# A change to a kernel

A Trainium2 kernel in raw Bass. Each change is traced through the code before it is run; then its result is given, and at the end why.

## The inputs

The reference program's inputs, by name, type and shape:

~~~text
x: float32 [4, 256, 256]
ctx_1024: float32 [4, 256, 128]
L0_xattn_in_proj_w: float32 [256, 128]
L0_xattn_conv_w: float32 [256, 4]
L0_xattn_conv_b: float32 [256]
L0_xattn_x_proj_w: float32 [40, 256]
L0_xattn_dt_proj_w: float32 [256, 8]
L0_xattn_dt_proj_b: float32 [256]
L0_xattn_A_log: float32 [256, 16]
L0_xattn_D: float32 [256]
L0_ffn_w1: float32 [1024, 256]
L0_ffn_g1: float32 [256]
L0_ffn_w2: float32 [1024, 256]
L0_ffn_g2: float32 [256]
L0_ffn_w3: float32 [256, 1024]
L0_ffn_g3: float32 [1024]
~~~

## The kernel

This version passes the check below.

~~~python
from contextlib import ExitStack
import numpy as np
import concourse.bass as bass
from concourse import mybir
ALU = mybir.AluOpType
ACT = mybir.ActivationFunctionType
AX = mybir.AxisListType.X
F32 = mybir.dt.float32
BF16 = mybir.dt.bfloat16
P = 128
B, L, DM, DI, DS, DC, DR = 4, 256, 128, 256, 16, 4, 8
D, H = 256, 1024
T = B * L
HALF = T // 2
NE = DI // P
NK = L // P
PAIRS = DS // 2
SPLIT = 3
QUAD = 32
DT_ROW = SPLIT * QUAD
XP = DT_ROW + DR
MAGIC = 12582912.0
LN_EPS, RMS_EPS, AMAX_MIN, QMAX = 1e-5, 1e-8, 1e-4, 127.0
C_CONVW, C_CONVB, C_DTB, C_ALOG, C_D, C_END = 0, 8, 10, 12, 44, 46
BANK_B, BANK_C, BANK_Y, BANK_T, BANK_GATE, BANK_UP, BANK_T2 = 0, 2, 3, 4, 5, 6, 7
def build(nc, params, ctx_t, in_w, xproj_w, dt_w, x, w1, w2, w3, g12, g3, out):
    with ExitStack() as stack:
        def sb(name, shape, dt=F32):
            return stack.enter_context(nc.sbuf_tensor(name, shape, dt))
        def sem(name):
            return stack.enter_context(nc.semaphore(name))
        ps = stack.enter_context(nc.psum_tensor("ps", [P, 8, 512], F32))
        prm = sb("prm", [P, C_END])
        ctx_sb = sb("ctx_sb", [P, T])
        inw = sb("inw", [P, DI])
        xpw = sb("xpw", [P, NE, XP])
        dtw = sb("dtw", [P, DI])
        xin = sb("xin", [P, B, NK, D])
        wraw = sb("wraw", [P, 3, 2048])
        wq = sb("wq", [P, 3, 2048], BF16)
        g12b = sb("g12b", [P, 2, D])
        g3b = sb("g3b", [P, H])
        ident = sb("ident", [P, P])
        eye = sb("eye", [DT_ROW, QUAD], BF16)
        sel = sb("sel", [DT_ROW, QUAD, P], BF16)
        ones = sb("ones", [P, P])
        negm = sb("negm", [P, 1])
        rhalf = sb("rhalf", [P, 8])
        aneg = sb("aneg", [P, NE, DS])
        dhalf = sb("dhalf", [P, NE])
        xc = sb("xc", [P, NE, T])
        tmp = sb("tmp", [P, NE, T])
        u2 = sb("u2", [P, NE, T])
        ex = sb("ex", [P, NE, T])
        lo = sb("lo", [P, NE, T])
        pos = sb("pos", [P, NE, T])
        delta = sb("delta", [P, NE, T])
        du = sb("du", [P, NE, T])
        xd = sb("xd", [XP, T])
        parts = sb("parts", [DT_ROW, T], BF16)
        rest = sb("rest", [DT_ROW, HALF])
        mid = sb("mid", [DT_ROW, HALF], BF16)
        decay = sb("decay", [P, 2, 2, NE, L])
        bu = sb("bu", [P, 2, 2, NE, L])
        state = sb("state", [P, 2, 2, NE, L])
        hc = sb("hc", [P, 2, 2, NE, L])
        crow = sb("crow", [P, 2, 2, L])
        zst = sb("zst", [P, 8, 6])
        zmv = sb("zmv", [P, 8, 2])
        zr = sb("zr", [P, 8])
        zb = sb("zb", [P, 8])
        wsum = sb("wsum", [P, 3])
        ws = sb("ws", [P, 8, 3])
        yd = sb("yd", [P, NE, L])
        x1 = sb("x1", [P, NK, D])
        st = sb("st", [P, NK, 6])
        mv = sb("mv", [P, NK, 2])
        vs = sb("vs", [P, NK])
        rr = sb("rr", [P, NK])
        amax = sb("amax", [P, NK, 2])
        am = sb("am", [P, NK, 2])
        rcp = sb("rcp", [P, NK, 2])
        fq = sb("fq", [P, NK, 2])
        c1 = sb("c1", [P, NK])
        c2 = sb("c2", [P, NK])
        cc = sb("cc", [P, NK])
        ccsq = sb("ccsq", [P, NK])
        xq = sb("xq", [P, NK, 4, P], BF16)
        gt = sb("gt", [P, 2, 512])
        pm = sb("pm", [P, 512])
        hsq = sb("hsq", [P, H], BF16)
        ssq = sb("ssq", [P, NK])
        ms = sb("ms", [P, NK])
        r3 = sb("r3", [P, NK])
        rr3 = sb("rr3", [P, NK])
        amax3 = sb("amax3", [P, NK])
        am3 = sb("am3", [P, NK])
        rcp3 = sb("rcp3", [P, NK])
        f3 = sb("f3", [P, NK])
        so = sb("so", [P, NK])
        hqt = sb("hqt", [P, 8, P], BF16)
        ob = sb("ob", [P, NK, D])
        zhalf = ex[:].rearrange("p e (c l) -> p (e c) l", l=L)
        sz = pos[:].rearrange("p e (c l) -> p (e c) l", l=L)
        tq = xc[:, 0, :].rearrange("p (k g d) -> p k g d", k=NK, g=2)
        hb = tmp
        hg = lo
        names = """ld_params ld_ctx ld_proj ld_x ld_w ld_g consts eye_ready sel_ready proj_done conv_init
        conv_tap u_tanh u_done xdbl_done xd_done split_step split_done dtpre_done abs_done softplus_exp
        relu_done lo_step lo_done ln_done delta_step delta_done du_done alog_exp aneg_done
        zst_done zmv_done zscale_step zscale_done zhalf_done ztanh_done sz_done
        wabs_done wtotal_done ws_step winv_done wln_in wln_done wat_done wtanh_done wq_done
        bcast_b bcast_c decay_done bmul_done scan_done crow_done hc_done y_done
        gate_add gate_done yt_done x1_done st_done mv_done vs_done rr_done centred amax_done am_done
        rcp_done fq_done c1_done cc_step cc_done tq_done tqt_done xq_done ab_done gtanh_done pm_done hid_done
        ssq_done hg_done ms_done r3_done rr3_done amax3_done am3_done rcp3_done f3_done hq_done hqt_ps
        hqt_done o_done out_done""".split()
        s = {n: sem(n) for n in names}
        stored = [sem(f"stored{k}") for k in range(NK)]
        block = stack.enter_context(nc.Block())
        @block.sync
        def _(sp):
            sp.dma_start(prm[:], params).then_inc(s["ld_params"], 16)
            sp.dma_start(inw[:], in_w).then_inc(s["ld_ctx"], 16)
            sp.dma_start(ctx_sb[:], ctx_t).then_inc(s["ld_ctx"], 16)
            sp.dma_start(xpw[:], xproj_w.rearrange("(e p) r -> p e r", p=P)).then_inc(s["ld_proj"], 16)
            sp.dma_start(dtw[DT_ROW:XP, :], dt_w).then_inc(s["ld_proj"], 16)
            for n, w in enumerate((w1, w2, w3)):
                sp.dma_start(wraw[:, n, :].rearrange("p (k o) -> p k o", o=w.shape[1]),
                             w.rearrange("(k p) o -> p k o", p=P)).then_inc(s["ld_w"], 16)
            sp.dma_start(xin[:], x.rearrange("b (k p) d -> p b k d", p=P)).then_inc(s["ld_x"], 16)
            sp.dma_start(g12b[:], g12.partition_broadcast(P)).then_inc(s["ld_g"], 16)
            sp.dma_start(g3b[:], g3.partition_broadcast(P)).then_inc(s["ld_g"], 16)
            for b in range(B):
                for k in range(NK):
                    sp.wait_ge(s["out_done"], NK * b + k + 1)
                    sp.dma_start(out[b, k * P:(k + 1) * P, :], ob[:, k, :]).then_inc(stored[k], 16)
            for k in range(NK):
                sp.wait_ge(stored[k], 16 * B)
        @block.tensor
        def _(pe):
            pe.wait_ge(s["ld_ctx"], 32)
            for h in range(2):
                for e in range(NE):
                    pe.matmul(ps[:, 2 * h + e, :], inw[:, e * P:(e + 1) * P], ctx_sb[:, h * HALF:(h + 1) * HALF],
                              start=True, stop=True).then_inc(s["proj_done"], 1)
            pe.wait_ge(s["ld_proj"], 32)
            for h in range(2):
                pe.wait_ge(s["u_done"], NE * (h + 1))
                for e in range(NE):
                    last = pe.matmul(ps[0:XP, 4 + h, :], xpw[:, e, :], u2[:, e, h * HALF:(h + 1) * HALF],
                                     start=e == 0, stop=e == NE - 1)
                last.then_inc(s["xdbl_done"], 1)
            for h in range(2):
                pe.wait_ge(s["xd_done"], h + 1)
                for e in range(NE):
                    pe.matmul(ps[:, 2 * h + e, :], dtw[DT_ROW:XP, e * P:(e + 1) * P],
                              xd[DT_ROW:XP, h * HALF:(h + 1) * HALF], start=True, stop=True
                              ).then_inc(s["dtpre_done"], 1)
            pe.wait_ge(s["wabs_done"], 3)
            pe.wait_ge(s["consts"], 3)
            pe.matmul(ps[:, 6, 0:3], ones[:], wsum[:], start=True, stop=True).then_inc(s["wtotal_done"], 1)
            def spread_b(g):
                b, j = divmod(g, PAIRS)
                if g >= 2:
                    pe.wait_ge(s["bmul_done"], g - 1)
                for n in range(2):
                    last = pe.matmul(ps[:, BANK_B + g % 2, n * L:(n + 1) * L], sel[:, 2 * j + n, :],
                                     parts[:, b * L:(b + 1) * L], start=True, stop=True)
                last.then_inc(s["bcast_b"], 1)
            def spread_c(g):
                b, j = divmod(g, PAIRS)
                if g >= 1:
                    pe.wait_ge(s["crow_done"], g)
                for n in range(2):
                    last = pe.matmul(ps[:, BANK_C, n * L:(n + 1) * L], sel[:, DS + 2 * j + n, :],
                                     parts[:, b * L:(b + 1) * L], start=True, stop=True)
                last.then_inc(s["bcast_c"], 1)
            def sum_states(g):
                b, j = divmod(g, PAIRS)
                pe.wait_ge(s["hc_done"], g + 1)
                if j == 0 and b:
                    pe.wait_ge(s["gate_add"], b)
                for n in range(2):
                    last = pe.matmul(ps[:, BANK_Y, :], ident[:], hc[:, g % 2, n].rearrange("p e l -> p (e l)"),
                                     start=j == 0 and n == 0, stop=j == PAIRS - 1 and n == 1)
                last.then_inc(s["y_done"], 1)
            def gate_up(b, k, hh):
                m = 2 * (NK * b + k) + hh
                pe.wait_ge(s["xq_done"], NK * b + k + 1)
                if m:
                    pe.wait_ge(s["hid_done"], m)
                for g, bank in ((0, BANK_GATE), (1, BANK_UP)):
                    for kt in range(2):
                        last = pe.matmul(ps[:, bank, :], xq[:, k, 2 * g + kt, :],
                                         wq[:, g, kt * H + hh * 512:kt * H + hh * 512 + 512],
                                         start=kt == 0, stop=kt == 1)
                last.then_inc(s["ab_done"], 1)
            def down(b, k):
                i = NK * b + k
                pe.wait_ge(s["hq_done"], i + 1)
                for r in range(2):
                    pe.wait_ge(s["hqt_done"], 2 * i + r)
                    for c in range(4):
                        at = (4 * r + c) * P
                        last = pe.transpose(ps[:, BANK_T2, c * P:(c + 1) * P], hg[:, k, at:at + P], ident[:])
                    last.then_inc(s["hqt_ps"], 1)
                pe.wait_ge(s["hqt_done"], 2 * i + 2)
                if k:
                    pe.wait_ge(s["out_done"], i)
                for c in range(8):
                    last = pe.matmul(ps[:, BANK_T, 0:D], hqt[:, c, :], wq[:, 2, c * D:(c + 1) * D],
                                     start=c == 0, stop=c == 7)
                last.then_inc(s["o_done"], 1)
            def ffn(b, slot):
                if slot == 0:
                    pe.wait_ge(s["gate_done"], b + 1)
                    if b:
                        pe.wait_ge(s["out_done"], NK * b)
                    for k in range(NK):
                        for e in range(NE):
                            last = pe.transpose(ps[:, BANK_T, k * D + e * P:k * D + (e + 1) * P],
                                                yd[:, e, k * P:(k + 1) * P], ident[:])
                    last.then_inc(s["yt_done"], 1)
                if slot == 2:
                    for k, bank in ((0, BANK_T), (1, BANK_T2)):
                        pe.wait_ge(s["tq_done"], NK * b + k + 1)
                        if k == 0:
                            pe.wait_ge(s["x1_done"], b + 1)
                        elif b:
                            pe.wait_ge(s["hqt_done"], 2 * NK * b)
                        for c in range(4):
                            last = pe.transpose(ps[:, bank, c * P:(c + 1) * P],
                                                tq[:, k, c // 2, (c % 2) * P:(c % 2) * P + P], ident[:])
                        last.then_inc(s["tqt_done"], 1)
                if slot == 3:
                    if b == 0:
                        pe.wait_ge(s["wq_done"], 3)
                    gate_up(b, 0, 0)
                if slot == 4:
                    gate_up(b, 0, 1)
                    gate_up(b, 1, 0)
                if slot == 5:
                    gate_up(b, 1, 1)
                if slot == 6:
                    down(b, 0)
                if slot == 7:
                    down(b, 1)
            pe.wait_ge(s["sel_ready"], 1)
            pe.wait_ge(s["split_done"], 2)
            pe.wait_ge(s["relu_done"], 4)
            for g in range(3):
                if g < 2:
                    spread_b(g)
                    spread_c(g)
                else:
                    spread_b(g)
            for g in range(B * PAIRS):
                b, j = divmod(g, PAIRS)
                if g + 3 < B * PAIRS:
                    spread_b(g + 3)
                if g + 2 < B * PAIRS:
                    spread_c(g + 2)
                sum_states(g)
                if b:
                    ffn(b - 1, j)
            for j in range(PAIRS):
                ffn(B - 1, j)
        @block.scalar
        def _(act):
            act.wait_ge(s["ld_params"], 16)
            act.activation(aneg[:].rearrange("p e n -> p (e n)"), prm[:, C_ALOG:C_D], ACT.Exp
                           ).then_inc(s["alog_exp"], 1)
            for h in range(2):
                for e in range(NE):
                    act.wait_ge(s["proj_done"], 2 * h + e + 1)
                    act.activation(xc[:, e, h * HALF:(h + 1) * HALF], ps[:, 2 * h + e, :], ACT.Identity,
                                   bias=prm[:, C_CONVB + e:C_CONVB + e + 1],
                                   scale=prm[:, C_CONVW + 4 * e + 3:C_CONVW + 4 * e + 4]).then_inc(s["conv_init"], 1)
            for h in range(2):
                for e in range(NE):
                    act.wait_ge(s["conv_tap"], 3 * (2 * h + e + 1))
                    act.activation(tmp[:, e, h * HALF:(h + 1) * HALF], xc[:, e, h * HALF:(h + 1) * HALF],
                                   ACT.Tanh, scale=0.5).then_inc(s["u_tanh"], 1)
            for h in range(2):
                act.wait_ge(s["xdbl_done"], h + 1)
                act.activation(xd[:, h * HALF:(h + 1) * HALF], ps[0:XP, 4 + h, :], ACT.Copy, scale=0.5
                               ).then_inc(s["xd_done"], 1)
            for n in range(3):
                act.wait_ge(s["ld_w"], 48)
                act.activation(wq[:, n, :], wraw[:, n, :], ACT.Abs, accum_out=wsum[:, n:n + 1]
                               ).then_inc(s["wabs_done"], 1)
            act.wait_ge(s["u_done"], 4)
            for i in range(4):
                h, e = divmod(i, 2)
                act.wait_ge(s["dtpre_done"], i + 1)
                half = slice(h * HALF, (h + 1) * HALF)
                act.activation(tmp[:, e, half], ps[:, i, :], ACT.Abs,
                               bias=prm[:, C_DTB + e:C_DTB + e + 1]).then_inc(s["abs_done"], 1)
                act.activation(pos[:, e, half], ps[:, i, :], ACT.Relu,
                               bias=prm[:, C_DTB + e:C_DTB + e + 1]).then_inc(s["relu_done"], 1)
                act.wait_ge(s["abs_done"], i + 1)
                act.activation(ex[:, e, half], tmp[:, e, half], ACT.Exp, scale=-1.0
                               ).then_inc(s["softplus_exp"], 1)
            act.wait_ge(s["softplus_exp"], 4)
            for h in range(2):
                act.activation(tmp[:, :, h * HALF:(h + 1) * HALF], ex[:, :, h * HALF:(h + 1) * HALF], ACT.Ln,
                               bias=1.0).then_inc(s["ln_done"], 1)
            act.wait_ge(s["wln_in"], 1)
            act.activation(ws[:, 4, :], ws[:, 3, :], ACT.Ln).then_inc(s["wln_done"], 1)
            def decays(g):
                b, j = divmod(g, PAIRS)
                if g == 0:
                    act.wait_ge(s["aneg_done"], 1)
                    act.wait_ge(s["consts"], 3)
                if j == 0 and b in (0, 2):
                    act.wait_ge(s["delta_done"], b // 2 + 1)
                if g >= 2:
                    act.wait_ge(s["scan_done"], g - 1)
                for n in range(2):
                    for e in range(NE):
                        last = act.activation(decay[:, g % 2, n, e, 1:L], delta[:, e, b * L + 1:(b + 1) * L],
                                              ACT.Exp, scale=aneg[:, e, 2 * j + n:2 * j + n + 1])
                last.then_inc(s["decay_done"], 1)
            def copy_c(g):
                act.wait_ge(s["bcast_c"], g + 1)
                if g >= 2:
                    act.wait_ge(s["hc_done"], g - 1)
                act.activation(crow[:, g % 2].rearrange("p n l -> p (n l)"), ps[:, BANK_C, :], ACT.Copy
                               ).then_inc(s["crow_done"], 1)
            def gate_tanh(b, k, hh):
                m = 2 * (NK * b + k) + hh
                act.wait_ge(s["ab_done"], m + 1)
                if k == 0 and hh == 0:
                    act.wait_ge(s["c1_done"], b + 1)
                if m >= 2:
                    act.wait_ge(s["pm_done"], m - 1)
                act.activation(gt[:, m % 2, :], ps[:, BANK_GATE, :], ACT.Tanh, scale=c1[:, k:k + 1]
                               ).then_inc(s["gtanh_done"], 1)
            def square(b, k):
                i = NK * b + k
                act.wait_ge(s["hid_done"], 2 * (i + 1))
                if i:
                    act.wait_ge(s["ssq_done"], i)
                if b:
                    act.wait_ge(s["ms_done"], i - 1)
                act.activation(hsq[:], hb[:, k, :], ACT.Square, scale=float(H) ** -0.5,
                               accum_out=ssq[:, k:k + 1]).then_inc(s["ssq_done"], 1)
            def copy_hq(b, k):
                i = NK * b + k
                for r in range(2):
                    act.wait_ge(s["hqt_ps"], 2 * i + r + 1)
                    if i:
                        act.wait_ge(s["o_done"], i)
                    act.activation(hqt[:, 4 * r:4 * r + 4, :].rearrange("p c t -> p (c t)"), ps[:, BANK_T2, :],
                                   ACT.Identity, bias=negm[:, 0:1]).then_inc(s["hqt_done"], 1)
            def ffn(b, slot):
                if slot == 4:
                    for k, bank in ((0, BANK_T), (1, BANK_T2)):
                        act.wait_ge(s["tqt_done"], NK * b + k + 1)
                        if b:
                            act.wait_ge(s["ab_done"], 4 * b)
                        act.activation(xq[:, k].rearrange("p c t -> p (c t)"), ps[:, bank, :], ACT.Identity,
                                       bias=negm[:, 0:1]).then_inc(s["xq_done"], 1)
                    gate_tanh(b, 0, 0)
                if slot == 5:
                    gate_tanh(b, 0, 1)
                    gate_tanh(b, 1, 0)
                if slot == 6:
                    gate_tanh(b, 1, 1)
                    square(b, 0)
                if slot == 7:
                    square(b, 1)
                    copy_hq(b, 0)
                if slot == 8:
                    copy_hq(b, 1)
            for g in range(B * PAIRS):
                b, j = divmod(g, PAIRS)
                decays(g)
                copy_c(g)
                if b == 0:
                    if j == 0:
                        act.wait_ge(s["zscale_done"], 1)
                        act.wait_ge(s["delta_done"], 2)
                    act.activation(sz[:, j, :], xin[:].rearrange("p b k d -> p (b k) d")[:, j, :], ACT.Tanh,
                                   bias=zb[:, j:j + 1], scale=zr[:, j:j + 1]).then_inc(s["ztanh_done"], 1)
                    if 1 <= j <= 3:
                        if j == 1:
                            act.wait_ge(s["winv_done"], 1)
                        act.activation(wraw[:, j - 1, :], wraw[:, j - 1, :], ACT.Tanh,
                                       scale=ws[:, 1, j - 1:j]).then_inc(s["wtanh_done"], 1)
                if b >= 2:
                    ffn(b - 2, j + PAIRS)
                if b:
                    ffn(b - 1, j)
            ffn(B - 2, PAIRS)
            for j in range(PAIRS + 1):
                ffn(B - 1, j)
        @block.gpsimd
        def _(pool):
            pool.memset(ident[:], 0.0).then_inc(s["eye_ready"], 1)
            pool.memset(eye[:], 0.0).then_inc(s["eye_ready"], 1)
            pool.memset(ones[:], 1.0).then_inc(s["consts"], 1)
            pool.memset(decay[:, :, :, :, 0:1], 0.0).then_inc(s["consts"], 1)
            pool.wait_ge(s["eye_ready"], 2)
            pool.affine_select(out=ident[:], in_=ident[:], compare_op=ALU.not_equal, fill=1.0, base=0,
                               pattern=[[-1, P]], channel_multiplier=1).then_inc(s["consts"], 1)
            for q in range(SPLIT):
                pool.wait_ge(s["eye_ready"], 2 + q)
                pool.affine_select(out=eye[:], in_=eye[:], compare_op=ALU.not_equal, fill=1.0,
                                   base=-QUAD * q, pattern=[[-1, QUAD]], channel_multiplier=1
                                   ).then_inc(s["eye_ready"], 1)
            pool.wait_ge(s["eye_ready"], 2 + SPLIT)
            pool.tensor_copy(sel[:], eye[:].unsqueeze(2).broadcast_to([DT_ROW, QUAD, P])
                             ).then_inc(s["sel_ready"], 1)
            pool.wait_ge(s["zmv_done"], 8)
            pool.memset(rhalf[:], -0.5).then_inc(s["zscale_step"], 1)
            pool.tensor_scalar(zr[:], zmv[:, :, 1], LN_EPS, None, ALU.add).then_inc(s["zscale_step"], 1)
            pool.wait_ge(s["zscale_step"], 2)
            pool.tensor_tensor(zb[:], zr[:], rhalf[:], ALU.pow).then_inc(s["zscale_step"], 1)
            pool.wait_ge(s["zscale_step"], 3)
            pool.tensor_scalar(zr[:], zb[:], 0.5, None, ALU.mult).then_inc(s["zscale_step"], 1)
            pool.wait_ge(s["zscale_step"], 4)
            pool.tensor_tensor(zb[:], zr[:], zmv[:, :, 0], ALU.mult).then_inc(s["zscale_step"], 1)
            pool.wait_ge(s["zscale_step"], 5)
            pool.tensor_scalar(zb[:], zb[:], -1.0, None, ALU.mult).then_inc(s["zscale_done"], 1)
            def times_c(g):
                pool.wait_ge(s["scan_done"], g + 1)
                pool.wait_ge(s["crow_done"], g + 1)
                if g >= 2:
                    pool.wait_ge(s["y_done"], g - 1)
                pool.tensor_tensor(hc[:, g % 2], state[:, g % 2],
                                   crow[:, g % 2].unsqueeze(2).broadcast_to([P, 2, NE, L]), ALU.mult
                                   ).then_inc(s["hc_done"], 1)
            def hidden_g(b, k):
                i = NK * b + k
                pool.wait_ge(s["hid_done"], 2 * (i + 1))
                if b:
                    pool.wait_ge(s["hqt_ps"], 2 * (i - 1))
                pool.tensor_tensor(hg[:, k, :], hb[:, k, :], g3b[:], ALU.mult).then_inc(s["hg_done"], 1)
            def hidden_rms(b, k):
                i = NK * b + k
                kk = slice(k, k + 1)
                pool.wait_ge(s["ssq_done"], i + 1)
                pool.wait_ge(s["cc_done"], b + 1)
                pool.tensor_scalar(ms[:, kk], ssq[:, kk], ccsq[:, kk], RMS_EPS, ALU.mult, ALU.add
                                   ).then_inc(s["ms_done"], 1)
                pool.wait_ge(s["ms_done"], i + 1)
                pool.tensor_tensor(r3[:, kk], ms[:, kk], rhalf[:, 0:1], ALU.pow).then_inc(s["r3_done"], 1)
                pool.wait_ge(s["r3_done"], i + 1)
                pool.tensor_tensor(rr3[:, kk], r3[:, kk], cc[:, kk], ALU.mult).then_inc(s["rr3_done"], 1)
            def ffn(b, slot):
                if slot == 1:
                    pool.wait_ge(s["mv_done"], b + 1)
                    pool.tensor_scalar(vs[:], mv[:, :, 1], 1.0 + RMS_EPS, LN_EPS * RMS_EPS, ALU.mult, ALU.add
                                       ).then_inc(s["vs_done"], 1)
                    pool.wait_ge(s["vs_done"], b + 1)
                    pool.tensor_tensor(rr[:], vs[:], rhalf[:, 0:NK], ALU.pow).then_inc(s["rr_done"], 1)
                if slot == 2:
                    pool.wait_ge(s["c1_done"], b + 1)
                    if b == 0:
                        pool.wait_ge(s["wat_done"], 1)
                    pool.tensor_scalar(c2[:], am[:, :, 1], ws[:, 7, 1:2], None, ALU.mult).then_inc(s["cc_step"], 1)
                    pool.wait_ge(s["cc_step"], 2 * b + 1)
                    pool.tensor_tensor(cc[:], c1[:], c2[:], ALU.mult).then_inc(s["cc_step"], 1)
                    pool.wait_ge(s["cc_step"], 2 * b + 2)
                    pool.tensor_tensor(ccsq[:], cc[:], cc[:], ALU.mult).then_inc(s["cc_done"], 1)
                if slot == 5:
                    hidden_g(b, 0)
                    hidden_rms(b, 0)
                if slot == 6:
                    hidden_g(b, 1)
                    hidden_rms(b, 1)
            for g in range(B * PAIRS):
                b, j = divmod(g, PAIRS)
                times_c(g)
                if b == 0:
                    if j == 0:
                        pool.wait_ge(s["delta_done"], 2)
                        pool.wait_ge(s["zscale_done"], 1)
                    pool.tensor_scalar(zhalf[:, j, :], xin[:].rearrange("p b k d -> p (b k) d")[:, j, :],
                                       zr[:, j:j + 1], zb[:, j:j + 1], ALU.mult, ALU.add
                                       ).then_inc(s["zhalf_done"], 1)
                if b:
                    ffn(b - 1, j)
            for j in range(PAIRS):
                ffn(B - 1, j)
        @block.vector
        def _(dve):
            for i in range(4):
                h, e = divmod(i, 2)
                dve.wait_ge(s["conv_init"], i + 1)
                acc = xc[:, e, h * HALF:(h + 1) * HALF].rearrange("p (b l) -> p b l", l=L)
                src = ps[:, i, :].rearrange("p (b l) -> p b l", l=L)
                for back in range(1, DC):
                    w = C_CONVW + DC * e + DC - 1 - back
                    if back > 1:
                        dve.wait_ge(s["conv_tap"], 3 * i + back - 1)
                    dve.scalar_tensor_tensor(out=acc[:, :, back:L], in0=src[:, :, 0:L - back],
                                             scalar=prm[:, w:w + 1], in1=acc[:, :, back:L], op0=ALU.mult,
                                             op1=ALU.add).then_inc(s["conv_tap"], 1)
            for i in range(4):
                h, e = divmod(i, 2)
                half = slice(h * HALF, (h + 1) * HALF)
                dve.wait_ge(s["u_tanh"], i + 1)
                dve.scalar_tensor_tensor(out=u2[:, e, half], in0=tmp[:, e, half], scalar=1.0,
                                         in1=xc[:, e, half], op0=ALU.add, op1=ALU.mult).then_inc(s["u_done"], 1)
            dve.wait_ge(s["alog_exp"], 1)
            dve.tensor_scalar(aneg[:], aneg[:], -1.0, None, ALU.mult).then_inc(s["aneg_done"], 1)
            dve.tensor_scalar(dhalf[:], prm[:, C_D:C_END], 0.5, None, ALU.mult)
            dve.memset(negm[:], -MAGIC)
            for h in range(2):
                half = slice(h * HALF, (h + 1) * HALF)
                dve.wait_ge(s["xd_done"], h + 1)
                dve.tensor_copy(parts[:, half], xd[0:DT_ROW, half]).then_inc(s["split_step"], 1)
                dve.wait_ge(s["split_step"], 4 * h + 1)
                dve.tensor_tensor(rest[:], xd[0:DT_ROW, half], parts[:, half], ALU.subtract
                                  ).then_inc(s["split_step"], 1)
                dve.wait_ge(s["split_step"], 4 * h + 2)
                dve.tensor_copy(mid[:], rest[:]).then_inc(s["split_step"], 1)
                dve.wait_ge(s["split_step"], 4 * h + 3)
                dve.tensor_copy(parts[QUAD:2 * QUAD, half], mid[QUAD:2 * QUAD, :]).then_inc(s["split_step"], 1)
                dve.tensor_tensor(parts[2 * QUAD:3 * QUAD, half], rest[2 * QUAD:3 * QUAD, :],
                                  mid[2 * QUAD:3 * QUAD, :], ALU.subtract).then_inc(s["split_done"], 1)
                dve.wait_ge(s["split_done"], h + 1)
            dve.wait_ge(s["ld_x"], 16)
            rows = xin[:].rearrange("p b k d -> p (b k) d")
            for i in range(8):
                dve.bn_stats(zst[:, i, :], rows[:, i, :]).then_inc(s["zst_done"], 1)
            for i in range(8):
                dve.wait_ge(s["zst_done"], i + 1)
                dve.bn_aggr(zmv[:, i, :], zst[:, i, :]).then_inc(s["zmv_done"], 1)
            for i in range(4):
                h, e = divmod(i, 2)
                half = slice(h * HALF, (h + 1) * HALF)
                dve.wait_ge(s["softplus_exp"], i + 1)
                dve.tensor_scalar(lo[:, e, half], ex[:, e, half], 1.0, None, ALU.add).then_inc(s["lo_step"], 1)
                dve.wait_ge(s["lo_step"], i + 1)
                dve.scalar_tensor_tensor(out=lo[:, e, half], in0=lo[:, e, half], scalar=-1.0,
                                         in1=ex[:, e, half], op0=ALU.add, op1=ALU.subtract
                                         ).then_inc(s["lo_done"], 1)
            dve.wait_ge(s["wtotal_done"], 1)
            dve.tensor_scalar(ws[:, 0, :], ps[:, 6, 0:3], 1.0 / (H * D), None, ALU.mult).then_inc(s["ws_step"], 1)
            dve.wait_ge(s["ws_step"], 1)
            dve.tensor_scalar(ws[:, 5, :], ws[:, 0, :], RMS_EPS, None, ALU.add).then_inc(s["ws_step"], 1)
            dve.tensor_scalar(ws[:, 2, :], ws[:, 0, :], -1.0, 1.0, ALU.mult, ALU.add).then_inc(s["ws_step"], 1)
            dve.wait_ge(s["ws_step"], 3)
            dve.reciprocal(ws[:, 1, :], ws[:, 5, :]).then_inc(s["winv_done"], 1)
            dve.reciprocal(ws[:, 6, :], ws[:, 2, :]).then_inc(s["ws_step"], 1)
            dve.wait_ge(s["ws_step"], 4)
            dve.scalar_tensor_tensor(out=ws[:, 2, :], in0=ws[:, 0, :], scalar=2.0, in1=ws[:, 6, :],
                                     op0=ALU.mult, op1=ALU.mult).then_inc(s["ws_step"], 1)
            dve.wait_ge(s["ws_step"], 5)
            dve.tensor_scalar(ws[:, 3, :], ws[:, 2, :], 1.0, None, ALU.add).then_inc(s["wln_in"], 1)
            dve.wait_ge(s["wln_in"], 1)
            dve.scalar_tensor_tensor(out=ws[:, 5, :], in0=ws[:, 3, :], scalar=-1.0, in1=ws[:, 2, :],
                                     op0=ALU.add, op1=ALU.subtract).then_inc(s["ws_step"], 1)
            dve.reciprocal(ws[:, 6, :], ws[:, 3, :]).then_inc(s["ws_step"], 1)
            dve.wait_ge(s["ws_step"], 7)
            dve.tensor_tensor(ws[:, 5, :], ws[:, 5, :], ws[:, 6, :], ALU.mult).then_inc(s["ws_step"], 1)
            for h in range(2):
                half = slice(h * HALF, (h + 1) * HALF)
                dve.wait_ge(s["ln_done"], h + 1)
                dve.wait_ge(s["lo_done"], 2 * (h + 1))
                dve.tensor_tensor(lo[:, :, half], tmp[:, :, half], lo[:, :, half], ALU.subtract
                                  ).then_inc(s["delta_step"], 1)
                dve.wait_ge(s["delta_step"], h + 1)
                dve.wait_ge(s["relu_done"], 2 * (h + 1))
                dve.tensor_tensor(delta[:, :, half], lo[:, :, half], pos[:, :, half], ALU.add
                                  ).then_inc(s["delta_done"], 1)
                dve.wait_ge(s["delta_done"], h + 1)
                dve.scalar_tensor_tensor(out=du[:, :, half], in0=u2[:, :, half], scalar=0.5,
                                         in1=delta[:, :, half], op0=ALU.mult, op1=ALU.mult
                                         ).then_inc(s["du_done"], 1)
            dve.wait_ge(s["wln_done"], 1)
            dve.wait_ge(s["ws_step"], 8)
            dve.tensor_tensor(ws[:, 6, :], ws[:, 4, :], ws[:, 5, :], ALU.subtract).then_inc(s["ws_step"], 1)
            dve.wait_ge(s["ws_step"], 9)
            dve.tensor_scalar(ws[:, 7, 1:3], ws[:, 6, 1:3], 0.5 / QMAX, None, ALU.mult)
            dve.tensor_scalar(ws[:, 7, 0:1], ws[:, 6, 0:1], 0.25 / QMAX, None, ALU.mult).then_inc(s["wat_done"], 1)
            def times_b(g):
                b, j = divmod(g, PAIRS)
                if j == 0 and b in (0, 2):
                    dve.wait_ge(s["du_done"], b // 2 + 1)
                dve.wait_ge(s["bcast_b"], g + 1)
                if g >= 2:
                    dve.wait_ge(s["scan_done"], g - 1)
                row = ps[:, BANK_B + g % 2, :].rearrange("p (n l) -> p n l", l=L)
                dve.tensor_tensor(bu[:, g % 2], row.unsqueeze(2).broadcast_to([P, 2, NE, L]),
                                  du[:, :, b * L:(b + 1) * L].unsqueeze(1).broadcast_to([P, 2, NE, L]),
                                  ALU.mult).then_inc(s["bmul_done"], 1)
            def scan(g):
                dve.wait_ge(s["decay_done"], g + 1)
                dve.wait_ge(s["bmul_done"], g + 1)
                if g >= 2:
                    dve.wait_ge(s["hc_done"], g - 1)
                dve.tensor_tensor_scan(state[:, g % 2].rearrange("p n e l -> p (n e l)"),
                                       decay[:, g % 2].rearrange("p n e l -> p (n e l)"),
                                       bu[:, g % 2].rearrange("p n e l -> p (n e l)"), 0.0,
                                       ALU.mult, ALU.add).then_inc(s["scan_done"], 1)
            def hidden(b, k, hh):
                m = 2 * (NK * b + k) + hh
                dve.wait_ge(s["gtanh_done"], m + 1)
                if m:
                    dve.wait_ge(s["hid_done"], m)
                dve.scalar_tensor_tensor(out=pm[:], in0=gt[:, m % 2, :], scalar=1.0, in1=ps[:, BANK_GATE, :],
                                         op0=ALU.add, op1=ALU.mult).then_inc(s["pm_done"], 1)
                dve.wait_ge(s["pm_done"], m + 1)
                if b and hh == 0:
                    dve.wait_ge(s["ssq_done"], NK * b + k - 1)
                    dve.wait_ge(s["hg_done"], NK * b + k - 1)
                dve.tensor_tensor(hb[:, k, hh * 512:(hh + 1) * 512], pm[:], ps[:, BANK_UP, :], ALU.mult
                                  ).then_inc(s["hid_done"], 1)
            def hidden_max(b, k):
                i = NK * b + k
                dve.wait_ge(s["hg_done"], i + 1)
                dve.tensor_reduce(amax3[:, k:k + 1], hg[:, k, :], AX, ALU.max, apply_absolute_value=True
                                  ).then_inc(s["amax3_done"], 1)
            def hidden_quant(b, k):
                i = NK * b + k
                kk = slice(k, k + 1)
                dve.wait_ge(s["rr3_done"], i + 1)
                dve.wait_ge(s["amax3_done"], i + 1)
                dve.tensor_scalar(am3[:, kk], amax3[:, kk], rr3[:, kk], AMAX_MIN, ALU.mult, ALU.max
                                  ).then_inc(s["am3_done"], 1)
                dve.wait_ge(s["am3_done"], i + 1)
                dve.reciprocal(rcp3[:, kk], am3[:, kk]).then_inc(s["rcp3_done"], 1)
                dve.tensor_tensor(so[:, kk], am3[:, kk], ws[:, 7, 2:3], ALU.mult)
                dve.wait_ge(s["rcp3_done"], i + 1)
                dve.tensor_scalar(f3[:, kk], rcp3[:, kk], rr3[:, kk], QMAX, ALU.mult, ALU.mult
                                  ).then_inc(s["f3_done"], 1)
                dve.wait_ge(s["f3_done"], i + 1)
                dve.tensor_scalar(hg[:, k, :], hg[:, k, :], f3[:, kk], MAGIC, ALU.mult, ALU.add
                                  ).then_inc(s["hq_done"], 1)
            def result(b, k):
                i = NK * b + k
                dve.wait_ge(s["o_done"], i + 1)
                if b:
                    dve.wait_ge(stored[k], 16 * b)
                dve.scalar_tensor_tensor(out=ob[:, k, :], in0=ps[:, BANK_T, 0:D], scalar=so[:, k:k + 1],
                                         in1=x1[:, k, :], op0=ALU.mult, op1=ALU.add).then_inc(s["out_done"], 1)
            def ffn(b, slot):
                if slot == 1:
                    dve.wait_ge(s["y_done"], PAIRS * (b + 1))
                    if b:
                        dve.wait_ge(s["yt_done"], b)
                    for e in range(NE):
                        last = dve.scalar_tensor_tensor(
                            out=yd[:, e, :], in0=u2[:, e, b * L:(b + 1) * L], scalar=dhalf[:, e:e + 1],
                            in1=ps[:, BANK_Y, e * L:(e + 1) * L], op0=ALU.mult, op1=ALU.add)
                    last.then_inc(s["gate_add"], 1)
                    dve.wait_ge(s["gate_add"], b + 1)
                    dve.wait_ge(s["sz_done"], 2 * (b + 1))
                    dve.tensor_tensor(yd[:], yd[:], sz[:, 2 * b:2 * b + 2, :], ALU.mult).then_inc(s["gate_done"], 1)
                if slot == 2:
                    dve.wait_ge(s["yt_done"], b + 1)
                    dve.tensor_tensor(x1[:].rearrange("p k d -> p (k d)"), ps[:, BANK_T, :],
                                      xin[:, b].rearrange("p k d -> p (k d)"), ALU.add).then_inc(s["x1_done"], 1)
                    dve.wait_ge(s["x1_done"], b + 1)
                    for k in range(NK):
                        last = dve.bn_stats(st[:, k, :], x1[:, k, :])
                    last.then_inc(s["st_done"], 1)
                    dve.wait_ge(s["st_done"], b + 1)
                    for k in range(NK):
                        last = dve.bn_aggr(mv[:, k, :], st[:, k, :])
                    last.then_inc(s["mv_done"], 1)
                    dve.wait_ge(s["mv_done"], b + 1)
                    if b == 0:
                        dve.wait_ge(s["ld_g"], 32)
                    for k in range(NK):
                        for g in range(2):
                            last = dve.scalar_tensor_tensor(out=tq[:, k, g, :], in0=x1[:, k, :],
                                                            scalar=mv[:, k, 0:1], in1=g12b[:, g, :],
                                                            op0=ALU.subtract, op1=ALU.mult)
                    last.then_inc(s["centred"], 1)
                    dve.wait_ge(s["centred"], b + 1)
                    dve.tensor_reduce(amax[:], tq[:], AX, ALU.max, apply_absolute_value=True
                                      ).then_inc(s["amax_done"], 1)
                if slot == 3:
                    dve.wait_ge(s["rr_done"], b + 1)
                    dve.wait_ge(s["amax_done"], b + 1)
                    for k in range(NK):
                        last = dve.tensor_scalar(am[:, k, :], amax[:, k, :], rr[:, k:k + 1], AMAX_MIN,
                                                 ALU.mult, ALU.max)
                    last.then_inc(s["am_done"], 1)
                    dve.wait_ge(s["am_done"], b + 1)
                    dve.reciprocal(rcp[:], am[:]).then_inc(s["rcp_done"], 1)
                    dve.wait_ge(s["wat_done"], 1)
                    dve.tensor_scalar(c1[:], am[:, :, 0], ws[:, 7, 0:1], None, ALU.mult).then_inc(s["c1_done"], 1)
                    dve.wait_ge(s["rcp_done"], b + 1)
                    dve.scalar_tensor_tensor(out=fq[:], in0=rcp[:], scalar=QMAX,
                                             in1=rr[:].unsqueeze(2).broadcast_to([P, NK, 2]),
                                             op0=ALU.mult, op1=ALU.mult).then_inc(s["fq_done"], 1)
                    dve.wait_ge(s["fq_done"], b + 1)
                    for k in range(NK):
                        for g in range(2):
                            last = dve.tensor_scalar(tq[:, k, g, :], tq[:, k, g, :], fq[:, k, g:g + 1], MAGIC,
                                                     ALU.mult, ALU.add)
                        last.then_inc(s["tq_done"], 1)
                if slot == 4:
                    hidden(b, 0, 0)
                if slot == 5:
                    hidden(b, 0, 1)
                    hidden(b, 1, 0)
                if slot == 6:
                    hidden(b, 1, 1)
                    hidden_max(b, 0)
                if slot == 7:
                    hidden_quant(b, 0)
                    hidden_max(b, 1)
                if slot == 8:
                    hidden_quant(b, 1)
                    result(b, 0)
                if slot == 9:
                    result(b, 1)
            times_b(0)
            for g in range(B * PAIRS):
                b, j = divmod(g, PAIRS)
                if g + 1 < B * PAIRS:
                    times_b(g + 1)
                scan(g)
                if b == 0:
                    dve.wait_ge(s["ztanh_done"], j + 1)
                    dve.wait_ge(s["zhalf_done"], j + 1)
                    dve.scalar_tensor_tensor(out=sz[:, j, :], in0=sz[:, j, :], scalar=1.0, in1=zhalf[:, j, :],
                                             op0=ALU.add, op1=ALU.mult).then_inc(s["sz_done"], 1)
                    if 2 <= j <= 4:
                        dve.wait_ge(s["wtanh_done"], j - 1)
                        dve.tensor_scalar(wq[:, j - 2, :], wraw[:, j - 2, :], MAGIC, MAGIC, ALU.add,
                                          ALU.subtract).then_inc(s["wq_done"], 1)
                if b >= 2:
                    ffn(b - 2, j + PAIRS)
                if b:
                    ffn(b - 1, j)
            ffn(B - 2, PAIRS)
            ffn(B - 2, PAIRS + 1)
            for j in range(PAIRS + 2):
                ffn(B - 1, j)
def kernel(x, ctx_1024, L0_xattn_in_proj_w, L0_xattn_conv_w, L0_xattn_conv_b, L0_xattn_x_proj_w,
           L0_xattn_dt_proj_w, L0_xattn_dt_proj_b, L0_xattn_A_log, L0_xattn_D, L0_ffn_w1, L0_ffn_g1,
           L0_ffn_w2, L0_ffn_g2, L0_ffn_w3, L0_ffn_g3):
    import concourse.bacc as bacc
    from concourse.bass_utils import run_bass_kernel_spmd
    def halves(a):
        a = np.asarray(a).reshape(NE, P, -1)
        return a.transpose(1, 0, 2).reshape(P, -1)
    xw = np.asarray(L0_xattn_x_proj_w).T
    arrays = {
        "params": np.concatenate([halves(L0_xattn_conv_w), halves(L0_xattn_conv_b), halves(L0_xattn_dt_proj_b),
                                  halves(L0_xattn_A_log), halves(L0_xattn_D)], axis=1),
        "ctx_t": np.asarray(ctx_1024).reshape(T, DM).T,
        "in_w": np.asarray(L0_xattn_in_proj_w).T,
        "xproj_w": np.concatenate([xw[:, DR:]] * SPLIT + [xw[:, :DR]], axis=1),
        "dt_w": np.asarray(L0_xattn_dt_proj_w).T,
        "x": np.asarray(x),
        "w1": np.asarray(L0_ffn_w1).T,
        "w2": np.asarray(L0_ffn_w2).T,
        "w3": np.asarray(L0_ffn_w3).T,
        "g12": np.stack([np.asarray(L0_ffn_g1), np.asarray(L0_ffn_g2)]),
        "g3": np.asarray(L0_ffn_g3),
    }
    arrays = {n: np.ascontiguousarray(a) for n, a in arrays.items()}
    nc = bacc.Bacc("TRN2", target_bir_lowering=False, num_devices=1)
    args = [nc.dram_tensor(n, a.shape, F32, kind="ExternalInput").ap() for n, a in arrays.items()]
    out = nc.dram_tensor("out", (B, L, D), F32, kind="ExternalOutput").ap()
    build(nc, *args, out)
    got = run_bass_kernel_spmd(nc, [arrays], core_ids=[0])
    return got.results[0]["out"]
~~~

## The check

Each version is built for the chip and then run in the instruction-level simulator with its race detector on. The run must end, and the outputs must be finite and agree with the reference within bounds. A version can fail by a data race, a semaphore race, a deadlock, NaN or inf, wrong values, a read of memory that it has not written, or a refusal by the build. The simulator fills memory that was never written with NaN and refuses most reads of bytes that still belong to an earlier tile. The race detector takes semaphore waits and drains, with what follows from them, as order. Queue order serves between TensorE's matmuls and transposes, except in the row-tile case below; on another engine it does not order a compute instruction's write after an earlier compute instruction's read, whatever the distance. It also counts as data races, when nothing orders them, two engines on one PSUM bank and 32-partition quadrant, reads included; two matmuls from different row tiles of one tiling mode into one bank and quadrant; and two Pool instructions in which different Q7 cores both read or both write the same 16 partitions, the cores being counted from each operand's start partition. A wait on an engine's compute instruction covers its earlier compute instructions. Most reads of SBUF or PSUM bytes last written under another tensor's name are refused, padding included.

## Change 1, to the kernel above

~~~diff
--- before.py
+++ after.py
@@ -249,18 +249,15 @@
             pe.wait_ge(s["sel_ready"], 1)
             pe.wait_ge(s["split_done"], 2)
             pe.wait_ge(s["relu_done"], 4)
+            spread_c(0)
             for g in range(3):
-                if g < 2:
-                    spread_b(g)
-                    spread_c(g)
-                else:
-                    spread_b(g)
+                spread_b(g)
             for g in range(B * PAIRS):
                 b, j = divmod(g, PAIRS)
                 if g + 3 < B * PAIRS:
                     spread_b(g + 3)
-                if g + 2 < B * PAIRS:
-                    spread_c(g + 2)
+                if g + 1 < B * PAIRS:
+                    spread_c(g + 1)
                 sum_states(g)
                 if b:
                     ffn(b - 1, j)
@@ -377,7 +374,8 @@
             for g in range(B * PAIRS):
                 b, j = divmod(g, PAIRS)
                 decays(g)
-                copy_c(g)
+                if g:
+                    copy_c(g - 1)
                 if b == 0:
                     if j == 0:
                         act.wait_ge(s["zscale_done"], 1)
@@ -393,6 +391,7 @@
                     ffn(b - 2, j + PAIRS)
                 if b:
                     ffn(b - 1, j)
+            copy_c(B * PAIRS - 1)
             ffn(B - 2, PAIRS)
             for j in range(PAIRS + 1):
                 ffn(B - 1, j)
~~~

### Trace

1. The hunks in order.
- PE prologue: `spread_c(0)` now comes first, then `spread_b(0..2)`. The old `spread_c(1)` leaves the prologue. Touches banks 0, 1, 2, `bcast_b`, `bcast_c`.
- PE loop: `spread_c(g + 2)` becomes `spread_c(g + 1)` under `g + 1 < 32`. Touches BANK_C (2), `crow_done`, `bcast_c`.
- ACT loop: `copy_c(g)` becomes `copy_c(g - 1)` for `g >= 1`, after `decays(g)`. Touches `crow`, `crow_done`, `hc_done`.
- ACT tail: `copy_c(31)` is added before `ffn(B - 2, PAIRS)`.

2. Counts. PE issues `spread_c` for 0, then 1..31 at trips 0..30: 32 in ascending order, so `bcast_c` ends at 32. ACT issues `copy_c` 0..30 at trips 1..31, then 31: 32, so `crow_done` ends at 32. No index is skipped or doubled, and each semaphore keeps one incrementing engine and exact ascending thresholds. Counts agree.

3. Prologue: is bank 2 free for `spread_c(0)`? It follows `pe.wait_ge(s["relu_done"], 4)`, which covers the ACT Abs and Relu reads of banks 0 to 3. Those reads waited on `dtpre_done`, so the matmuls from partitions 96 to 103, a different row position, are complete too. `sel` and `parts` are covered by `sel_ready` and `split_done` 2. `spread_b(2)` waits `bmul_done >= 1`, given by `times_b(0)`, which needs only `bcast_b` 1 and `du_done` 1. Closed.

4. BANK_C has one buffer. `spread_c(g)` waits `crow_done >= g`, which means `copy_c(g-1)` has finished its read. `copy_c(g)` waits `bcast_c >= g + 1`. Bank 2 has no other user in the loop, so PE and ACT alternate strictly. The `start=True` on the second column half clears status bits, not data, as the Trainium skill's PSUM page states, and nothing accumulates there. Closed.

5. `crow` slots. `copy_c(g)` writes slot `g % 2` after `hc_done >= g - 1`, so `times_c(g-2)`, the last reader of that slot, is complete. `times_c(g)` waits `crow_done >= g + 1`. The thresholds are inside the functions and move with the argument. No race.

6. First trips: can the later copy deadlock?
- ACT trip 0: `decays(0)`, then the `sz` tanh, whose waits `zscale_done` and `delta_done` 2 come from work before the loops. No copy.
- ACT trip 1: `decays(1)` has no scan wait, then `copy_c(0)` with `bcast_c` 1 ready, giving `crow_done` 1.
- Pool `times_c(0)`: scan 1 and crow 1, then `zhalf` 0.
- DVE trip 0 waits `zhalf_done` 1 after `scan(0)`. That needs ACT trip 1, which needs nothing later than `scan(0)`. No cycle.
- PE trip 0: `spread_b(3)` needs `bmul_done` 2, from `times_b(1)` before `scan(0)`. `spread_c(1)` needs `crow_done` 1. Both arrive.
- ACT trip 2: `decays(2)` needs scan 1; `copy_c(1)` needs `bcast_c` 2 from PE trip 0.

In general DVE trip g, for b = 0, needs crow g+1 from ACT trip g+1, whose `decays(g+1)` needs only `scan_done >= g`. That was met one DVE trip earlier. At g = 7 the copy falls in ACT trip 8, which has no ACT ffn work ahead of it. Closed.

7. Middle, entering b = 1. PE trip 8: `spread_c(9)` waits crow 9, from `copy_c(8)` in ACT trip 9; its `bcast_c` 9 came from PE trip 7. `sum_states(8)` waits `gate_add` 1, from DVE trip 9 slot 1. DVE trip 9 needs `bcast_b` 11 (PE trip 7), `decay_done` 10 (ACT trip 9) and `y_done` 8 (PE trip 7). ACT trip 9 needs scan 8. None waits on the blocked PE trip 8, so it proceeds.

8. The ffn slots are the tighter place: does ACT block in slot work before a copy that PE needs?
- ACT trip 12 copies 11 first, with `bcast_c` 12 from PE trip 10. Then slot 4 waits `tqt_done` from PE trip 10 and `ab_done` 1 from PE trip 11. PE trip 11 needs crow 12, already issued ahead of the slot work, and hc 12, from scan 12 and crow 12.
- PE trip 12 needs crow 13 from ACT trip 13, reached once `ab_done` 1 exists, which PE trip 11 gives. It then waits `hid_done` 1 (DVE trip 12) and 2 (DVE trip 13). ACT trip 13 runs its copy before waiting `ab_done` 2.
- PE trip 13 needs crow 14 from ACT trip 14; ACT trip 13 finishes on `ab_done` 3 from PE trip 12. Pool trip 13 runs `times_c(13)` before waiting `ssq_done` 1.
- PE trip 14 needs crow 15 from ACT trip 15; ACT trip 14 finishes on `ab_done` 4 from PE trip 13. `down(0,0)` waits `hq_done` 1 (DVE trip 15) and `hqt_done` 1 (ACT trip 15, after its copy).
- PE trip 15 needs crow 16 from ACT trip 16, where `copy_c(15)` precedes `copy_hq(0,1)`, which waits `hqt_ps` 3 from that PE trip. The order is the right way round.

Closed.

9. Trips 16 and 17, with two batches in play: `copy_c(16)` in ACT trip 17 needs `bcast_c` 17 from PE trip 15. PE trip 16 waits crow 17, then `gate_add` 2 and `out_done` 2 from DVE trip 17. DVE trip 17 needs `bcast_b` 19 and `y_done` 16 from PE trip 15, `o_done` 2 from PE trip 15, and decay 18 from ACT trip 17. No loop.

10. End. `copy_c(30)` in ACT trip 31 precedes slot 7's `copy_hq(2,0)`, which needs PE trip 30 and hence hc 31 and crow 31: order good. PE trip 30 issued `spread_c(31)` after crow 31, then `sum_states(30)`. The tail `copy_c(31)` precedes `ffn(B - 2, PAIRS)`, whose `copy_hq(2,1)` needs PE trip 31 and therefore hc 32. Had the copy stood after it, a cycle would form; it stands before. Closed.

11. Did another access lean on the moved waits? PE trip g formerly waited crow g+2, at ACT trip g+1 after the decays; now crow g+1, at the same ACT position. ACT trip g formerly waited `bcast_c` g+1 and now g, both issued in PE trip g-2. Only ACT's `hc_done` wait weakens, from g-1 to g-2. ACT's other buffers carry their own guards: `decay` by `scan_done`, `gt` by `pm_done`, `hsq` by `ssq_done`, `ssq` by `ms_done`, `xq` by `ab_done`, `hqt` by `o_done`, `sz` by `delta_done`, `wraw` by `winv_done`. Pool's crow wait now covers more of ACT, not less. Closed.

12. No new operand, shape or buffer appears, and the values are unchanged: `crow[g % 2]` still holds pair g when `times_c(g)` reads it. The riskiest new access is the delayed write of `crow` and the reload of bank 2; `act.wait_ge(s["hc_done"], g - 1)` and `pe.wait_ge(s["crow_done"], g)` close them, and the tail copy stands ahead of `copy_hq`. No fault was found; the forecast is a pass.

Verdict before the run: it passes the check (chance of passing: 95 in 100).

### Result

The version passed the check.

## Why change 1 passed

A near version deadlocked:

~~~text
DeadlockException: Deadlock detected!
simulate(): machine quiescent with 19 timeline(s) still parked — deadlock:
  Core 0: ACT waits for PE, PE waits for ACT.
  Core 0: ACT is stuck at I-900 (EventSemaphore, just before kernel.py:338): ab_done (Sem173) is 0 and must be >= 1. PE I-249 (Matmult, kernel.py:195) would add 1, but comes 8 instructions after I-239, where PE is stuck; 15 more instructions would add to it.
  Core 0: PE is stuck at I-239 (Matmult, kernel.py:176): crow_done (Sem151) is 12 and must be >= 13. ACT I-909 (Activation, kernel.py:329) would add 1, but comes 7 instructions after I-900, where ACT is stuck; 19 more instructions would add to it.
[cut]
~~~

From that version to this one:

~~~diff
--- before.py
+++ after.py
@@ -250,16 +250,13 @@
             pe.wait_ge(s["split_done"], 2)
             pe.wait_ge(s["relu_done"], 4)
+            spread_c(0)
             for g in range(3):
-                if g < 2:
-                    spread_b(g)
-                    spread_c(g)
-                else:
-                    spread_b(g)
+                spread_b(g)
             for g in range(B * PAIRS):
                 b, j = divmod(g, PAIRS)
                 if g + 3 < B * PAIRS:
                     spread_b(g + 3)
-                if g + 2 < B * PAIRS:
-                    spread_c(g + 2)
+                if g + 1 < B * PAIRS:
+                    spread_c(g + 1)
                 sum_states(g)
                 if b:
~~~

The tight place is ACT trip 12, the first to reach slot 4. There `gate_tanh(0, 0, 0)` waits `ab_done` 1, which `gate_up(0, 0, 0)` gives in PE trip 11. Before that, PE trip 11 must pass its `spread_c` and `sum_states(11)`.

In this version it issues `spread_c(g + 1)`, that is `spread_c(12)`, with `pe.wait_ge(s["crow_done"], g)` at 12. `copy_c(11)` supplies that count at the head of ACT trip 12, ahead of the slot work. `sum_states(11)` needs `hc_done` 12, which needs the same crow 12. So PE reaches `gate_up` and ACT goes on.

The near version already copied one trip late on ACT, but PE still issued `spread_c(g + 2)`. PE trip 11 therefore wanted crow 13 for `spread_c(13)`. `copy_c(12)` gives it only in ACT trip 13, behind the `ab_done` wait. The message shows this pair: `crow_done` is 12 and must be 13, `ab_done` is 0 and must be 1, and each missing increment lies behind the other engine's stuck instruction. The deciding line is `spread_c(g + 1)`; the prologue drops `spread_c(1)`, because it now comes in PE trip 0, and issues `spread_c(0)` ahead of `spread_b(0)`. The rule, from the code and the message: a queue blocked at a wait cannot reach a later increment.

The trace in hindsight. The forecast was right. Step 8 decided it: it follows ACT trip 12 and finds crow 12 issued ahead of the `ab_done` 1 wait, the exact place where the near version stopped. Step 10's check of the tail copy ahead of `copy_hq(2, 1)` closes the matching risk at the end. The pass settles, for the simulator, the deadlock question of steps 6 to 10 and the race questions of steps 3, 4, 5 and 11. Step 10's cycle with the tail copy placed later is not run, though it follows from the code. The pass settles nothing about the chip.

To carry over. When a copy out of a single PSUM bank is delayed by one trip, recount how far ahead the producer refills that bank. Check that each refill's wait is met by a copy issued before the copying engine blocks on later work of the producer.
